# Image self-attention with residual, then a top-two mixture-of-experts feed-forward layer

A Trainium2 kernel in raw Bass, and a series of changes to it. Each change is traced through the code, then its result is given.

The kernel handles four images in two halves of 512 tokens. TensorE does the matmuls and transposes, ScalarE the exponentials, GELUs and many PSUM copies, VectorE the statistics, routing and gated sums, and GpSimd constants, powers and some subtractions. The expert layer runs as 32 units `g`, one per half, expert and hidden block: `layer1` fills `ps_z`, ScalarE writes GELU results into ring slots `g % RING`, and `layer2`, issued `LAG` units later, accumulates high and low float16 parts into `ps_y`. The eight PSUM banks are reused from stage to stage under different names. Each engine runs its own program, and only semaphore increments and `wait_ge` lines order one engine against another.

## The inputs

The reference program's inputs, by name, type and shape:

~~~text
x: float32 [4, 64, 16, 16]
L0_conv_wq: float32 [16, 64]
L0_conv_bq: float32 [16]
L0_conv_wk: float32 [16, 64]
L0_conv_bk: float32 [16]
L0_conv_wv: float32 [64, 64]
L0_conv_bv: float32 [64]
L0_ffn_Wr: float32 [64, 8]
L0_ffn_br: float32 [8]
L0_ffn_ln_g: float32 [8, 64]
L0_ffn_ln_b: float32 [8, 64]
L0_ffn_W1: float32 [8, 64, 256]
L0_ffn_b1: float32 [8, 256]
L0_ffn_W2: float32 [8, 256, 64]
L0_ffn_b2: float32 [8, 64]
~~~

## The kernel

This version passes the check below.

~~~python
from contextlib import ExitStack
import concourse.bass as bass
from concourse import mybir
F32 = mybir.dt.float32
F16 = mybir.dt.float16
U32 = mybir.dt.uint32
ALU = mybir.AluOpType
ACT = mybir.ActivationFunctionType
AX_X = mybir.AxisListType.X
P = 128
IMAGES, C, PIX = 4, 64, 256
D = 16
E, HID = 8, 256
HALVES = 2
IMG = IMAGES // HALVES
TOK = IMG * PIX
TILES = TOK // P
PT = PIX // P
J = HID // P
UNITS = E * J
CA = C + 1
EPS_C, EPS_T = 1e-6, 1e-5
SX = 2.0 ** 8
SW = 2.0 ** 8
SG = 2.0 ** -8
RING = 4
FFN_LOADS = 9
LAG = 3
def cast_on_act(g):
    return g % 4 != 3
def sub_on_pool(g):
    return g % 2 == 1
def count(which, g):
    return sum(1 for i in range(g + 1) if which(i))
def build_block(nc, x, wq, bq, wk, bk, wv, bv, wr, br, ln_g, ln_b, w1, b1, w2, b2, out):
    with ExitStack() as ctx:
        def sb(name, shape, dt=F32):
            return ctx.enter_context(nc.sbuf_tensor(name, shape, dt))
        def sem(name):
            return ctx.enter_context(nc.semaphore(name))
        banks = ctx.enter_context(nc.psum_tensor("banks", [P, 8, 512], F32))
        BK = [[banks[:, 4 * h + i, :] for i in range(4)] for h in range(HALVES)]
        ps_xT = [BK[h][0][:, 0:TILES * C].rearrange("p (t c) -> p t c", t=TILES) for h in range(HALVES)]
        ps_xn = [BK[h][1] for h in range(HALVES)]
        ps_G = [BK[h][2] for h in range(HALVES)]
        ps_V = [BK[h][3][:, 0:TILES * C].rearrange("p (t c) -> p t c", t=TILES) for h in range(HALVES)]
        ps_S = [[BK[h][i].rearrange("p (t m) -> p t m", t=PT) for i in range(IMG)] for h in range(HALVES)]
        ps_PT = [[BK[h][2 + i] for i in range(IMG)] for h in range(HALVES)]
        ps_O = [BK[h][0].rearrange("p (t c) -> p t c", t=TILES) for h in range(HALVES)]
        ps_F = [BK[h][1] for h in range(HALVES)]
        ps_L = [BK[h][2][:, 0:TILES * E].rearrange("p (t e) -> p t e", t=TILES) for h in range(HALVES)]
        ps_wT = [BK[h][3] for h in range(HALVES)]
        ps_B2 = [BK[h][2][:, 0:TILES * C].rearrange("p (t c) -> p t c", t=TILES) for h in range(HALVES)]
        ps_z = [BK[0][0], BK[0][1]]
        ps_y = [BK[0][2 + i].rearrange("p (t c) -> p t c", t=TILES) for i in range(2)]
        ps_out = [BK[1][h] for h in range(HALVES)]
        ps_AT = BK[0][2][0:CA, 0:CA]
        ps_WvT = BK[0][3][0:CA, 0:C]
        ps_gb = BK[1][3][:, 0:2 * E]
        ps_b1 = BK[1][3][:, 0:2 * UNITS].rearrange("p (k j e) -> p k j e", k=2, j=J)
        X = sb("X", [C, IMAGES, PIX])
        WqA = sb("WqA", [D, CA])
        WkA = sb("WkA", [D, CA])
        WvA = sb("WvA", [C, CA])
        WrF = sb("WrF", [P, E])
        WrS = sb("WrS", [P, E], F16)
        brB = sb("brB", [P, E])
        GB = sb("GB", [2 * E, P])
        gT = sb("gT", [P, 2 * E])
        b1R = sb("b1R", [E, HID])
        b1C = sb("b1C", [P, 2, J, E])
        b1S = sb("b1S", [P, J, E])
        b2F = sb("b2F", [E, C])
        b2S = sb("b2S", [E, C])
        W1F = sb("W1F", [P, E, HID])
        W1G = sb("W1G", [P, E, HID])
        W1S = sb("W1S", [P, E, J, P], F16)
        W2F = sb("W2F", [P, E, J, C])
        W2S = sb("W2S", [P, E, J, 2, C], F16)
        ident = sb("ident", [P, P])
        iota = sb("iota", [P, E])
        half = sb("half", [P, 2 * TILES])
        AT = sb("AT", [CA, CA])
        WvT = sb("WvT", [CA, C])
        def both(name, shape, dt=F32):
            return [sb(f"{name}{h}", shape, dt) for h in range(HALVES)]
        xT = both("xT", [P, TILES, C])
        st = both("st", [P, TILES, 6])
        mv = both("mv", [P, TILES, 2])
        base1 = both("base1", [P, TILES])
        rs1 = both("rs1", [P, TILES])
        XnT = both("XnT", [P, TILES, CA])
        XN = both("XN", [CA, TOK])
        GS = both("GS", [CA, TOK])
        VT = both("VT", [P, TILES, CA])
        nmax = both("nmax", [P, TILES])
        PR = both("PR", [P, TILES, PIX])
        PTs = both("PTs", [P, IMG, PT, PIX])
        rsum = both("rsum", [P, TILES])
        T = both("T", [P, TILES, C])
        st2 = both("st2", [P, TILES, 6])
        mv2 = both("mv2", [P, TILES, 2])
        base2 = both("base2", [P, 2, TILES])
        rs2 = both("rs2", [P, 2, TILES])
        rs2s = both("rs2s", [P, TILES])
        X2 = both("X2", [P, TILES, 2, C])
        XH = both("XH", [P, TOK], F16)
        XL = both("XL", [P, TOK], F16)
        inv2 = both("inv2", [P, TILES])
        ratio = both("ratio", [P, TILES])
        LG = both("LG", [P, TILES, E])
        top = both("top", [P, TILES, 8])
        topi = both("topi", [P, TILES, 8], U32)
        topf = both("topf", [P, TILES, 2])
        gap = both("gap", [P, TILES])
        th = both("th", [P, TILES])
        wab = both("wab", [P, 2, TILES])
        hot = both("hot", [P, 2, TILES, E])
        gate = both("gate", [P, TILES, E])
        part = both("part", [P, 2, TILES, E])
        gateT = both("gateT", [E, TOK])
        acc = both("acc", [P, TILES, 2, C])
        fin = both("fin", [P, TILES, C])
        OUT = both("OUT", [C, TOK])
        H32 = sb("H32", [P, RING, TOK])
        HH = sb("HH", [P, RING, TOK], F16)
        HL = sb("HL", [P, RING, TOK], F16)
        x_in = [sem(f"x_in{h}") for h in range(HALVES)]
        qkv_in = sem("qkv_in")
        ffn_in = sem("ffn_in")
        w1_in = [sem(f"w1_in{e}") for e in range(E // 2)]
        w2_in = sem("w2_in")
        out_done = [sem(f"out_done{h}") for h in range(HALVES)]
        pool_step = sem("pool_step")
        consts_ready = sem("consts_ready")
        vec_step = sem("vec_step")
        AT_ps = sem("AT_ps")
        WvT_ps = sem("WvT_ps")
        AT_ready = sem("AT_ready")
        WvT_ready = sem("WvT_ready")
        gT_ps = sem("gT_ps")
        gT_ready = sem("gT_ready")
        b1_ps = sem("b1_ps")
        b1_ready = sem("b1_ready")
        b2_ready = sem("b2_ready")
        Wr_ready = sem("Wr_ready")
        W1_scaled = sem("W1_scaled")
        W1_hi = sem("W1_hi")
        W1_ready = sem("W1_ready")
        W2_hi = sem("W2_hi")
        W2_ready = sem("W2_ready")
        xT_ps = sem("xT_ps")
        var1_ready = sem("var1_ready")
        rs1_ready = sem("rs1_ready")
        xnT_ready = sem("xnT_ready")
        xT_copied = sem("xT_copied")
        xn_ps = sem("xn_ps")
        xn_ready = sem("xn_ready")
        G_ps = sem("G_ps")
        G_ready = sem("G_ready")
        V_ps = sem("V_ps")
        V_ready = sem("V_ready")
        S_ps = sem("S_ps")
        nmax_ready = sem("nmax_ready")
        prob_ready = sem("prob_ready")
        PT_ps = sem("PT_ps")
        PT_act = sem("PT_act")
        PT_dve = sem("PT_dve")
        O_ps = sem("O_ps")
        var2_ready = sem("var2_ready")
        rs2_ready = sem("rs2_ready")
        rs2b_ready = sem("rs2b_ready")
        x2_ready = sem("x2_ready")
        F_ps = sem("F_ps")
        XH_ready = sem("XH_ready")
        XL_ready = sem("XL_ready")
        L_ps = sem("L_ps")
        gap_ready = sem("gap_ready")
        th_ready = sem("th_ready")
        gate_ready = sem("gate_ready")
        wT_ps = sem("wT_ps")
        gateT_ready = sem("gateT_ready")
        B2_ps = sem("B2_ps")
        acc_ready = sem("acc_ready")
        z_ready = sem("z_ready")
        h32_ready = sem("h32_ready")
        hh_act = sem("hh_act")
        hh_dve = sem("hh_dve")
        hl_pool = sem("hl_pool")
        hl_dve = sem("hl_dve")
        layer2_done = sem("layer2_done")
        y_used = sem("y_used")
        fin_ready = sem("fin_ready")
        out_ps = sem("out_ps")
        out_ready = sem("out_ready")
        block = ctx.enter_context(nc.Block())
        def wait_hh(eng, g):
            if cast_on_act(g):
                eng.wait_ge(hh_act, count(cast_on_act, g))
            else:
                eng.wait_ge(hh_dve, g + 1 - count(cast_on_act, g))
        def wait_hl(eng, g):
            if sub_on_pool(g):
                eng.wait_ge(hl_pool, count(sub_on_pool, g))
            else:
                eng.wait_ge(hl_dve, g + 1 - count(sub_on_pool, g))
        @block.sync
        def _(sp):
            for h in range(HALVES):
                sp.dma_start(X[:, IMG * h:IMG * (h + 1), :],
                             x[IMG * h:IMG * (h + 1)].rearrange("b c y z -> c b (y z)")).then_inc(x_in[h], 16)
            sp.dma_start(WqA[:, 0:C], wq).then_inc(qkv_in, 16)
            sp.dma_start(WqA[:, C:CA], bq.rearrange("(d a) -> d a", a=1)).then_inc(qkv_in, 16)
            sp.dma_start(WkA[:, 0:C], wk).then_inc(qkv_in, 16)
            sp.dma_start(WkA[:, C:CA], bk.rearrange("(d a) -> d a", a=1)).then_inc(qkv_in, 16)
            sp.dma_start(WvA[:, 0:C], wv).then_inc(qkv_in, 16)
            sp.dma_start(WvA[:, C:CA], bv.rearrange("(d a) -> d a", a=1)).then_inc(qkv_in, 16)
            for k in range(2):
                sp.dma_start(GB[0:E, C * k:C * k + C], ln_g).then_inc(ffn_in, 16)
                sp.dma_start(GB[E:2 * E, C * k:C * k + C], ln_b).then_inc(ffn_in, 16)
                sp.dma_start(WrF[C * k:C * k + C, :], wr).then_inc(ffn_in, 16)
            sp.dma_start(b1R[:, :], b1).then_inc(ffn_in, 16)
            sp.dma_start(b2F[:, :], b2).then_inc(ffn_in, 16)
            sp.dma_start(brB[:, :], br.rearrange("(a e) -> a e", a=1).broadcast_to([P, E])).then_inc(ffn_in, 16)
            for q in range(E // 2):
                for k in range(2):
                    sp.dma_start(W1F[C * k:C * k + C, 2 * q:2 * q + 2, :],
                                 w1[2 * q:2 * q + 2].rearrange("e d h -> d e h")).then_inc(w1_in[q], 16)
                if q == 0:
                    sp.dma_start(W2F[:, :, :, :].rearrange("p e j d -> p e (j d)"),
                                 w2.rearrange("e (p j) d -> p e (j d)", j=J)).then_inc(w2_in, 16)
            for h in range(HALVES):
                sp.wait_ge(out_ready, h + 1)
                sp.dma_start(out[IMG * h:IMG * (h + 1)].rearrange("b c y z -> c b (y z)"),
                             OUT[h][:, :].rearrange("c (b n) -> c b n", b=IMG)).then_inc(out_done[h], 16)
            for h in range(HALVES):
                sp.wait_ge(out_done[h], 16)
        @block.gpsimd
        def _(pool):
            nc.gpsimd.memset(ident[:, :], 0.0).then_inc(pool_step, 1)
            pool.wait_ge(pool_step, 1)
            nc.gpsimd.affine_select(out=ident[:, :], in_=ident[:, :], compare_op=ALU.not_equal, fill=1.0,
                                    base=0, pattern=[[-1, P]], channel_multiplier=1)\
                .then_inc(consts_ready, 1)
            nc.gpsimd.memset(half[:, :], -0.5).then_inc(consts_ready, 1)
            for h in range(HALVES):
                last = nc.gpsimd.memset(XnT[h][:, :, C:CA], 1.0)
            last.then_inc(consts_ready, 1)
            for h in range(HALVES):
                nc.gpsimd.memset(VT[h][:, :, C:CA], 1.0)
                nc.gpsimd.memset(acc[h][:, :, 1, :], 0.0)
            for e in range(E):
                last = nc.gpsimd.memset(iota[:, e:e + 1], float(e))
            last.then_inc(consts_ready, 1)
            for h in range(HALVES):
                pool.wait_ge(var1_ready, h + 1)
                if h == 0:
                    pool.wait_ge(consts_ready, 2)
                nc.gpsimd.tensor_tensor(rs1[h][:, :], base1[h][:, :], half[:, 0:TILES], ALU.pow)\
                    .then_inc(rs1_ready, 1)
            def scale_w1(q):
                pool.wait_ge(w1_in[q], 32)
                if q == 0:
                    pool.wait_ge(gT_ready, 1)
                es = slice(2 * q, 2 * q + 2)
                nc.gpsimd.tensor_tensor(W1G[:, es, :], W1F[:, es, :],
                                        gT[:, es].unsqueeze(2).broadcast_to([P, 2, HID]),
                                        ALU.mult).then_inc(W1_scaled, 1)
            scale_w1(0)
            scale_w1(1)
            for h in range(HALVES):
                pool.wait_ge(var2_ready, h + 1)
                nc.gpsimd.tensor_tensor(rs2[h][:, 0, :], base2[h][:, 0, :], half[:, 0:TILES], ALU.pow)\
                    .then_inc(rs2_ready, 1)
                nc.gpsimd.tensor_tensor(rs2[h][:, 1, :], base2[h][:, 1, :], half[:, 0:TILES], ALU.pow)\
                    .then_inc(rs2b_ready, 1)
            scale_w1(2)
            scale_w1(3)
            for g in range(HALVES * UNITS):
                if sub_on_pool(g):
                    r = g % RING
                    pool.wait_ge(h32_ready, g + 1)
                    wait_hh(pool, g)
                    if g >= RING:
                        pool.wait_ge(layer2_done, g - RING + 1)
                    nc.gpsimd.tensor_tensor(HL[:, r, :], H32[:, r, :], HH[:, r, :], ALU.subtract)\
                        .then_inc(hl_pool, 1)
        @block.scalar
        def _(act):
            act.wait_ge(AT_ps, 1)
            nc.scalar.copy(AT[:, :], ps_AT).then_inc(AT_ready, 1)
            act.wait_ge(WvT_ps, 1)
            nc.scalar.copy(WvT[:, :], ps_WvT).then_inc(WvT_ready, 1)
            for h in range(HALVES):
                act.wait_ge(xn_ps, h + 1)
                nc.scalar.copy(XN[h][:, :], ps_xn[h][0:CA, :]).then_inc(xn_ready, 1)
                act.wait_ge(xnT_ready, h + 1)
                nc.scalar.copy(xT[h][:, :, :], ps_xT[h]).then_inc(xT_copied, 1)
            for h in range(HALVES):
                act.wait_ge(G_ps, h + 1)
                nc.scalar.copy(GS[h][:, :], ps_G[h][0:CA, :]).then_inc(G_ready, 1)
            for h in range(HALVES):
                for i in range(IMG):
                    act.wait_ge(nmax_ready, IMG * h + i + 1)
                    for t in range(PT):
                        k = PT * i + t
                        last = nc.scalar.activation(PR[h][:, k, :], ps_S[h][i][:, t, :], ACT.Exp,
                                                    bias=nmax[h][:, k:k + 1])
                    last.then_inc(prob_ready, 1)
            for h in range(HALVES):
                act.wait_ge(PT_ps, IMG * h + 1)
                nc.scalar.copy(PTs[h][:, 0, :, :], ps_PT[h][0].rearrange("p (t n) -> p t n", t=PT))\
                    .then_inc(PT_act, 1)
            def split_w1(q):
                act.wait_ge(W1_scaled, q + 1)
                for e in range(2 * q, 2 * q + 2):
                    last = nc.scalar.copy(W1S[:, e, :, :], W1G[:, e, :].rearrange("p (m j) -> p j m", j=J))
                last.then_inc(W1_hi, 1)
            split_w1(0)
            act.wait_ge(w2_in, 16)
            nc.scalar.mul(W2S[:, :, :, 0, :], W2F[:, :, :, :], SW).then_inc(W2_hi, 1)
            split_w1(1)
            for h in range(HALVES):
                act.wait_ge(F_ps, h + 1)
                nc.scalar.copy(XH[h][:, :], ps_F[h]).then_inc(XH_ready, 1)
            for h in range(HALVES):
                act.wait_ge(gap_ready, h + 1)
                nc.scalar.activation(th[h][:, :], gap[h][:, :], ACT.Tanh, scale=0.5).then_inc(th_ready, 1)
                act.wait_ge(wT_ps, h + 1)
                nc.scalar.copy(gateT[h][:, :], ps_wT[h][0:E, :]).then_inc(gateT_ready, 1)
            split_w1(2)
            split_w1(3)
            def output(h):
                act.wait_ge(out_ps, h + 1)
                nc.scalar.copy(OUT[h][:, :], ps_out[h][0:C, :]).then_inc(out_ready, 1)
            act.wait_ge(b1_ready, 1)
            for g in range(HALVES * UNITS):
                e, j = (g % UNITS) // J, g % J
                r = g % RING
                if g == UNITS + 8:
                    output(0)
                act.wait_ge(z_ready, g + 1)
                if g >= RING:
                    wait_hl(act, g - RING)
                    act.wait_ge(layer2_done, g - RING + 1)
                if cast_on_act(g):
                    nc.scalar.activation(HH[:, r, :], ps_z[g % 2], ACT.Gelu, bias=b1S[:, j, e:e + 1],
                                         scale=1.0 / (SX * SW)).then_inc(hh_act, 1)
                nc.scalar.activation(H32[:, r, :], ps_z[g % 2], ACT.Gelu, bias=b1S[:, j, e:e + 1],
                                     scale=1.0 / (SX * SW)).then_inc(h32_ready, 1)
            output(1)
        @block.vector
        def _(dve):
            chain = [0]
            def step(ins):
                chain[0] += 1
                ins.then_inc(vec_step, 1)
                dve.wait_ge(vec_step, chain[0])
            def stats(src, s6, m2):
                for t in range(TILES):
                    last = nc.vector.bn_stats(s6[:, t, :], src[:, t, :])
                step(last)
                for t in range(TILES):
                    last = nc.vector.bn_aggr(m2[:, t, :], s6[:, t, :])
                step(last)
            for h in range(HALVES):
                dve.wait_ge(xT_ps, h + 1)
                stats(ps_xT[h], st[h], mv[h])
                nc.vector.tensor_scalar(base1[h][:, :], mv[h][:, :, 1], EPS_C, None, ALU.add)\
                    .then_inc(var1_ready, 1)
            dve.wait_ge(gT_ps, 1)
            nc.vector.tensor_scalar(gT[:, 0:E], ps_gb[:, 0:E], SW, None, ALU.mult)
            nc.vector.tensor_copy(gT[:, E:2 * E], ps_gb[:, E:2 * E]).then_inc(gT_ready, 1)
            for h in range(HALVES):
                dve.wait_ge(rs1_ready, h + 1)
                if h == 0:
                    dve.wait_ge(consts_ready, 3)
                for t in range(TILES):
                    last = nc.vector.tensor_scalar(XnT[h][:, t, 0:C], ps_xT[h][:, t, :], mv[h][:, t, 0:1],
                                                   rs1[h][:, t:t + 1], ALU.subtract, ALU.mult)
                last.then_inc(xnT_ready, 1)
            dve.wait_ge(ffn_in, 16 * FFN_LOADS)
            step(nc.vector.tensor_scalar(WrS[:, :], WrF[:, :], SW, None, ALU.mult))
            nc.vector.scalar_tensor_tensor(out=WrS[C:P, :], in0=WrF[C:P, :], scalar=SW, in1=WrS[C:P, :],
                                           op0=ALU.mult, op1=ALU.subtract).then_inc(Wr_ready, 1)
            nc.vector.tensor_scalar(b2S[:, :], b2F[:, :], 1.0 / SG, None, ALU.mult).then_inc(b2_ready, 1)
            for h in range(HALVES):
                dve.wait_ge(V_ps, h + 1)
                if h == 0:
                    dve.wait_ge(consts_ready, 4)
                nc.vector.tensor_copy(VT[h][:, :, 0:C], ps_V[h]).then_inc(V_ready, 1)
            for h in range(HALVES):
                for i in range(IMG):
                    dve.wait_ge(S_ps, IMG * h + i + 1)
                    nc.vector.tensor_reduce(nmax[h][:, PT * i:PT * i + PT], ps_S[h][i], AX_X, ALU.max,
                                            negate=True).then_inc(nmax_ready, 1)
            for h in range(HALVES):
                dve.wait_ge(PT_ps, IMG * h + 2)
                nc.vector.tensor_copy(PTs[h][:, 1, :, :], ps_PT[h][1].rearrange("p (t n) -> p t n", t=PT))\
                    .then_inc(PT_dve, 1)
            def rest_w1(q):
                dve.wait_ge(W1_hi, q + 1)
                for e in range(2 * q, 2 * q + 2):
                    last = nc.vector.tensor_tensor(W1S[C:P, e, :, :],
                                                   W1G[C:P, e, :].rearrange("p (m j) -> p j m", j=J),
                                                   W1S[C:P, e, :, :], ALU.subtract)
                last.then_inc(W1_ready, 1)
            for h in range(HALVES):
                dve.wait_ge(O_ps, h + 1)
                step(nc.vector.reciprocal(rsum[h][:, :], ps_O[h][:, :, C]))
                dve.wait_ge(xT_copied, h + 1)
                for t in range(TILES):
                    last = nc.vector.scalar_tensor_tensor(out=T[h][:, t, :], in0=ps_O[h][:, t, 0:C],
                                                          scalar=rsum[h][:, t:t + 1], in1=xT[h][:, t, :],
                                                          op0=ALU.mult, op1=ALU.add)
                step(last)
                stats(T[h], st2[h], mv2[h])
                nc.vector.tensor_scalar(base2[h][:, 0, :], mv2[h][:, :, 1], 1.0 + EPS_T, EPS_T * EPS_T,
                                        ALU.mult, ALU.add)
                nc.vector.tensor_scalar(base2[h][:, 1, :], mv2[h][:, :, 1], EPS_T, None, ALU.add)\
                    .then_inc(var2_ready, 1)
            rest_w1(0)
            for h in range(HALVES):
                dve.wait_ge(rs2_ready, h + 1)
                step(nc.vector.tensor_scalar(rs2s[h][:, :], rs2[h][:, 0, :], SX, None, ALU.mult))
                for t in range(TILES):
                    last = nc.vector.tensor_scalar(X2[h][:, t, :, :],
                                                   T[h][:, t, :].unsqueeze(1).broadcast_to([P, 2, C]),
                                                   mv2[h][:, t, 0:1],
                                                   rs2s[h][:, t:t + 1], ALU.subtract, ALU.mult)
                last.then_inc(x2_ready, 1)
            dve.wait_ge(W2_hi, 1)
            nc.vector.scalar_tensor_tensor(out=W2S[:, :, :, 1, :].rearrange("p e j d -> p (e j) d"),
                                           in0=W2F[:, :, :, :].rearrange("p e j d -> p (e j) d"), scalar=SW,
                                           in1=W2S[:, :, :, 0, :].rearrange("p e j d -> p (e j) d"),
                                           op0=ALU.mult, op1=ALU.subtract).then_inc(W2_ready, 1)
            for h in range(HALVES):
                dve.wait_ge(XH_ready, h + 1)
                nc.vector.tensor_tensor(XL[h][:, :], ps_F[h], XH[h][:, :], ALU.subtract).then_inc(XL_ready, 1)
            rest_w1(1)
            dve.wait_ge(b1_ps, 1)
            step(nc.vector.tensor_copy(b1C[:, :, :, :], ps_b1))
            nc.vector.tensor_tensor(b1S[:, :, :], b1C[:, 0, :, :], b1C[:, 1, :, :], ALU.add).then_inc(b1_ready, 1)
            for h in range(HALVES):
                dve.wait_ge(rs2b_ready, h + 1)
                step(nc.vector.reciprocal(inv2[h][:, :], rs2s[h][:, :]))
                step(nc.vector.scalar_tensor_tensor(out=ratio[h][:, :], in0=rs2[h][:, 1, :], scalar=1.0 / SW,
                                                    in1=inv2[h][:, :], op0=ALU.mult, op1=ALU.mult))
                dve.wait_ge(L_ps, h + 1)
                for t in range(TILES):
                    last = nc.vector.scalar_tensor_tensor(out=LG[h][:, t, :], in0=ps_L[h][:, t, :],
                                                          scalar=ratio[h][:, t:t + 1], in1=brB[:, :],
                                                          op0=ALU.mult, op1=ALU.add)
                step(last)
                for t in range(TILES):
                    last = nc.vector.max(top[h][:, t, :], LG[h][:, t, :])
                step(last)
                nc.vector.tensor_tensor(gap[h][:, :], top[h][:, :, 0], top[h][:, :, 1], ALU.subtract)\
                    .then_inc(gap_ready, 1)
                for t in range(TILES):
                    last = nc.vector.max_index(topi[h][:, t, :], top[h][:, t, :], LG[h][:, t, :])
                step(last)
                step(nc.vector.tensor_copy(topf[h][:, :, :], topi[h][:, :, 0:2]))
                for k in range(2):
                    last = nc.vector.tensor_tensor(hot[h][:, k, :, :],
                                                   iota[:, :].unsqueeze(1).broadcast_to([P, TILES, E]),
                                                   topf[h][:, :, k:k + 1].broadcast_to([P, TILES, E]),
                                                   ALU.is_equal)
                dve.wait_ge(th_ready, h + 1)
                for k in range(2):
                    last = nc.vector.tensor_scalar(wab[h][:, k, :], th[h][:, :], (0.5 - k) * SG, 0.5 * SG,
                                                   ALU.mult, ALU.add)
                step(last)
                for k in range(2):
                    last = nc.vector.tensor_tensor(part[h][:, k, :, :], hot[h][:, k, :, :],
                                                   wab[h][:, k, :].unsqueeze(2).broadcast_to([P, TILES, E]),
                                                   ALU.mult)
                step(last)
                nc.vector.tensor_tensor(gate[h][:, :, :], part[h][:, 0, :, :], part[h][:, 1, :, :], ALU.add)\
                    .then_inc(gate_ready, 1)
            for h in range(HALVES):
                dve.wait_ge(B2_ps, h + 1)
                if h == 0:
                    dve.wait_ge(consts_ready, 4)
                nc.vector.tensor_tensor(acc[h][:, :, 0, :], T[h][:, :, :], ps_B2[h], ALU.add)\
                    .then_inc(acc_ready, 1)
            rest_w1(2)
            rest_w1(3)
            def gated_sum(s):
                h, e = s // E, s % E
                dve.wait_ge(layer2_done, J * (s + 1))
                if e > 0:
                    dve.wait_ge(y_used, s)
                else:
                    dve.wait_ge(acc_ready, h + 1)
                for t in range(TILES):
                    a = acc[h][:, t, :, :].rearrange("p k c -> p (k c)")
                    last = nc.vector.scalar_tensor_tensor(out=a, in0=ps_y[s % 2][:, t, :],
                                                          scalar=gate[h][:, t, e:e + 1], in1=a,
                                                          op0=ALU.mult, op1=ALU.add)
                last.then_inc(y_used, 1)
                if e == E - 1:
                    dve.wait_ge(y_used, s + 1)
                    nc.vector.tensor_tensor(fin[h][:, :, :], acc[h][:, :, 0, :], acc[h][:, :, 1, :], ALU.add)\
                        .then_inc(fin_ready, 1)
            for g in range(HALVES * UNITS):
                r = g % RING
                if not (cast_on_act(g) and sub_on_pool(g)):
                    dve.wait_ge(h32_ready, g + 1)
                if not cast_on_act(g):
                    nc.vector.tensor_copy(HH[:, r, :], H32[:, r, :]).then_inc(hh_dve, 1)
                if not sub_on_pool(g):
                    wait_hh(dve, g)
                    if g >= RING:
                        dve.wait_ge(layer2_done, g - RING + 1)
                    nc.vector.tensor_tensor(HL[:, r, :], H32[:, r, :], HH[:, r, :], ALU.subtract)\
                        .then_inc(hl_dve, 1)
                if g > LAG + 1 and (g - LAG) % J == J - 1:
                    gated_sum((g - LAG) // J - 1)
            for s in range((HALVES * UNITS - LAG) // J - 1, HALVES * E):
                gated_sum(s)
        @block.tensor
        def _(pe):
            pe.wait_ge(consts_ready, 1)
            for h in range(HALVES):
                pe.wait_ge(x_in[h], 16)
                for t in range(TILES):
                    last = nc.tensor.transpose(ps_xT[h][:, t, :], X[:, IMG * h + t // PT, P * (t % PT):P * (t % PT) + P],
                                               ident[0:C, 0:C])
                last.then_inc(xT_ps, 1)
            pe.wait_ge(qkv_in, 16 * 6)
            nc.tensor.matmul(ps_AT, WkA[:, :], WqA[:, :], start=True, stop=True).then_inc(AT_ps, 1)
            nc.tensor.transpose(ps_WvT, WvA[:, :], ident[0:C, 0:C]).then_inc(WvT_ps, 1)
            pe.wait_ge(ffn_in, 16 * FFN_LOADS)
            nc.tensor.transpose(ps_gb, GB[:, :], ident[0:2 * E, 0:2 * E]).then_inc(gT_ps, 1)
            for h in range(HALVES):
                pe.wait_ge(xnT_ready, h + 1)
                for t in range(TILES):
                    last = nc.tensor.transpose(ps_xn[h][0:CA, P * t:P * t + P], XnT[h][:, t, :], ident[:, :])
                last.then_inc(xn_ps, 1)
            pe.wait_ge(AT_ready, 1)
            pe.wait_ge(WvT_ready, 1)
            pe.wait_ge(gT_ready, 1)
            for h in range(HALVES):
                pe.wait_ge(xn_ready, h + 1)
                nc.tensor.matmul(ps_G[h][0:CA, :], AT[:, :], XN[h][:, :], start=True, stop=True).then_inc(G_ps, 1)
                for t in range(TILES):
                    last = nc.tensor.matmul(ps_V[h][:, t, :], XN[h][:, P * t:P * t + P], WvT[:, :],
                                            start=True, stop=True)
                last.then_inc(V_ps, 1)
            for h in range(HALVES):
                pe.wait_ge(G_ready, h + 1)
                pe.wait_ge(xT_copied, h + 1)
                for i in range(IMG):
                    for t in range(PT):
                        k = PT * i + t
                        last = nc.tensor.matmul(ps_S[h][i][:, t, :], XN[h][:, P * k:P * k + P],
                                                GS[h][:, PIX * i:PIX * i + PIX], start=True, stop=True)
                    last.then_inc(S_ps, 1)
            for h in range(HALVES):
                pe.wait_ge(V_ready, h + 1)
                for i in range(IMG):
                    pe.wait_ge(prob_ready, IMG * h + i + 1)
                    for t in range(PT):
                        for m in range(PT):
                            c = PIX * m + P * t
                            last = nc.tensor.transpose(ps_PT[h][i][:, c:c + P], PR[h][:, PT * i + t, P * m:P * m + P],
                                                       ident[:, :])
                    last.then_inc(PT_ps, 1)
            for h in range(HALVES):
                for i in range(IMG):
                    if i == 0:
                        pe.wait_ge(PT_act, h + 1)
                    else:
                        pe.wait_ge(PT_dve, h + 1)
                    for t in range(PT):
                        for m in range(PT):
                            last = nc.tensor.matmul(ps_O[h][:, PT * i + t, 0:CA], PTs[h][:, i, m, P * t:P * t + P],
                                                    VT[h][:, PT * i + m, :], start=(m == 0), stop=(m == PT - 1))
                last.then_inc(O_ps, 1)
            for h in range(HALVES):
                pe.wait_ge(x2_ready, h + 1)
                for t in range(TILES):
                    last = nc.tensor.transpose(ps_F[h][:, P * t:P * t + P],
                                               X2[h][:, t, :, :].rearrange("p k c -> p (k c)"), ident[:, :])
                last.then_inc(F_ps, 1)
            for q in range(E // 2):
                pe.wait_ge(w1_in[q], 32)
            for e in range(E):
                for j in range(J):
                    nc.tensor.matmul(ps_b1[:, 0, j, e:e + 1], W1F[0:C, e, :].rearrange("p (m j) -> p j m", j=J)[:, j, :],
                                     gT[0:C, E + e:E + e + 1], start=True, stop=True)
            for j in range(J):
                last = nc.tensor.transpose(ps_b1[:, 1, j, :], b1R[:, :].rearrange("e (m j) -> e j m", j=J)[:, j, :],
                                           ident[0:E, 0:E])
            last.then_inc(b1_ps, 1)
            for h in range(HALVES):
                pe.wait_ge(XL_ready, h + 1)
                if h == 0:
                    pe.wait_ge(Wr_ready, 1)
                for t in range(TILES):
                    nc.tensor.matmul(ps_L[h][:, t, :], XH[h][:, P * t:P * t + P], WrS[:, :], start=True, stop=False)
                    last = nc.tensor.matmul(ps_L[h][:, t, :], XL[h][:, P * t:P * t + P], WrS[:, :],
                                            start=False, stop=True)
                last.then_inc(L_ps, 1)
            pe.wait_ge(b1_ready, 1)
            for h in range(HALVES):
                pe.wait_ge(gate_ready, h + 1)
                for t in range(TILES):
                    last = nc.tensor.transpose(ps_wT[h][0:E, P * t:P * t + P], gate[h][:, t, :], ident[:, :])
                last.then_inc(wT_ps, 1)
            pe.wait_ge(b2_ready, 1)
            for h in range(HALVES):
                pe.wait_ge(gateT_ready, h + 1)
                for t in range(TILES):
                    last = nc.tensor.matmul(ps_B2[h][:, t, :], gateT[h][:, P * t:P * t + P], b2S[:, :],
                                            start=True, stop=True)
                last.then_inc(B2_ps, 1)
            def layer1(g):
                h, e, j = g // UNITS, (g % UNITS) // J, g % J
                pe.wait_ge(W1_ready, e // 2 + 1)
                if g >= 2:
                    pe.wait_ge(h32_ready, g - 1)
                nc.tensor.matmul(ps_z[g % 2], W1S[:, e, j, :], XH[h][:, :], start=True, stop=False)
                nc.tensor.matmul(ps_z[g % 2], W1S[:, e, j, :], XL[h][:, :], start=False, stop=True)\
                    .then_inc(z_ready, 1)
            def layer2(g):
                e, j, s = (g % UNITS) // J, g % J, g // J
                if j == 0 and s >= 2:
                    pe.wait_ge(y_used, s - 1)
                wait_hh(pe, g)
                wait_hl(pe, g)
                for t in range(TILES):
                    hh = HH[:, g % RING, P * t:P * t + P]
                    hl = HL[:, g % RING, P * t:P * t + P]
                    nc.tensor.matmul(ps_y[s % 2][:, t, :], hh, W2S[:, e, j, :, :],
                                     start=(j == 0 and t == 0), stop=False, skip_group_check=True)
                    last = nc.tensor.matmul(ps_y[s % 2][:, t, 0:C], hl, W2S[:, e, j, 0, :],
                                            start=False, stop=(j == J - 1), skip_group_check=True)
                last.then_inc(layer2_done, 1)
            def final(h):
                pe.wait_ge(fin_ready, h + 1)
                for t in range(TILES):
                    last = nc.tensor.transpose(ps_out[h][0:C, P * t:P * t + P], fin[h][:, t, :], ident[:, :])
                last.then_inc(out_ps, 1)
            pe.wait_ge(W2_ready, 1)
            pe.wait_ge(acc_ready, HALVES)
            for g in range(HALVES * UNITS + LAG):
                if g < HALVES * UNITS:
                    layer1(g)
                if g >= LAG:
                    layer2(g - LAG)
                if g == UNITS + LAG + 4:
                    final(0)
            final(1)
_INS = ['x', 'L0_conv_wq', 'L0_conv_bq', 'L0_conv_wk', 'L0_conv_bk', 'L0_conv_wv', 'L0_conv_bv',
        'L0_ffn_Wr', 'L0_ffn_br', 'L0_ffn_ln_g', 'L0_ffn_ln_b', 'L0_ffn_W1', 'L0_ffn_b1', 'L0_ffn_W2',
        'L0_ffn_b2']
_OUTS = [((4, 64, 16, 16), 'float32')]
def kernel(**inputs):
    import numpy as _np
    import concourse.bacc as _bacc
    from concourse import mybir as _mybir
    from concourse.bass_utils import run_bass_kernel_spmd as _run
    nc = _bacc.Bacc("TRN2", target_bir_lowering=False, num_devices=1)
    arrays, args = {}, []
    for name in _INS:
        a = _np.ascontiguousarray(inputs[name])
        arrays[f"in_{name}_dram"] = a
        args.append(nc.dram_tensor(f"in_{name}_dram", a.shape, _mybir.dt.from_np(a.dtype), kind="ExternalInput").ap())
    for i, (shape, dtype) in enumerate(_OUTS):
        dt = _mybir.dt.from_np(_np.dtype(dtype))
        args.append(nc.dram_tensor(f"out_{i}_dram", shape, dt, kind="ExternalOutput").ap())
    build_block(nc, *args)
    r = _run(nc, [arrays], core_ids=[0])
    got = tuple(r.results[0][f"out_{i}_dram"] for i in range(len(_OUTS)))
    return got[0]
~~~

## The check

Each version is built for the chip and then run in the instruction-level simulator with its race detector on. The run must end, and the outputs must be finite and agree with the reference within bounds. A version can fail by a data race (a PSUM bank conflict among them), a semaphore race, a deadlock, NaN or inf, wrong values, a read of memory that it has not written, or a refusal by the build. The simulator fills memory that was never written with NaN and refuses most reads of bytes that still belong to an earlier tile.

## Change 1, to the kernel above

~~~diff
--- before.py
+++ after.py
@@ -539,7 +539,6 @@
                     last = nc.tensor.transpose(ps_xn[h][0:CA, P * t:P * t + P], XnT[h][:, t, :], ident[:, :])
                 last.then_inc(xn_ps, 1)
             pe.wait_ge(AT_ready, 1)
-            pe.wait_ge(WvT_ready, 1)
             pe.wait_ge(gT_ready, 1)
             for h in range(HALVES):
                 pe.wait_ge(xn_ready, h + 1)
~~~

The change removes the TensorE wait on `WvT_ready` that stood ahead of the loop computing `ps_G` and `ps_V`. Two things are to be checked: whether the ScalarE copy into `WvT` is complete before the first `ps_V` matmul reads `WvT`, and whether ScalarE's read of `ps_WvT` is over before `ps_V[0]` is written in the same bank.

ScalarE's program opens with `nc.scalar.copy(AT[:, :], ps_AT)`, then `nc.scalar.copy(WvT[:, :], ps_WvT)`, then the copy into `XN[0]` that raises `xn_ready`. TensorE reads `WvT` only in the eight `ps_V` matmuls, all behind `pe.wait_ge(xn_ready, h + 1)`. The Trainium skill's page "PSUM — Partial Sum Buffer" gives ScalarE a strict FIFO queue and says that an increment attached to an engine instruction fires on completion. The `WvT` copy, second in that queue, is therefore over when the `XN[0]` copy, third in it, brings `xn_ready` to 1.

`ps_WvT` is `BK[0][3][0:CA, 0:C]`, and `ps_V[0]` takes the first 256 columns of the same bank. The only reader of `ps_WvT` is that second ScalarE copy, and the first `ps_V[0]` matmul stands behind `xn_ready` at 1, so the read precedes the write.

The other shared banks keep printed guards. `AT_ready` covers `ps_AT` in `BK[0][2]`, where `ps_G[0]` lands, and `gT_ready` covers `ps_gb` in `BK[1][3]`, where `ps_V[1]` lands.

Verdict: it passes the check.

Result: the version passed the check.

## Change 2, to the kernel above

~~~diff
--- before.py
+++ after.py
@@ -255,7 +255,7 @@
             for h in range(HALVES):
                 pool.wait_ge(var1_ready, h + 1)
                 if h == 0:
-                    pool.wait_ge(consts_ready, 2)
+                    pool.wait_ge(consts_ready, 4)
                 nc.gpsimd.tensor_tensor(rs1[h][:, :], base1[h][:, :], half[:, 0:TILES], ALU.pow)\
                     .then_inc(rs1_ready, 1)
             def scale_w1(q):
~~~

The change raises the GpSimd wait ahead of the first `rs1` power from `consts_ready` 2 to `consts_ready` 4. Two things are to be checked: whether all four `consts_ready` increments come from instructions that can finish without passing this wait, and whether the `half` memset is complete before the `ALU.pow` instruction reads `half`.

The increments of `consts_ready` come from the `affine_select` on `ident`, the memset of `half`, the second `XnT` memset and the last of the eight `iota` memsets. All four stand above the `rs1` loop in GpSimd's own program, and the only wait among them is `pool.wait_ge(pool_step, 1)`, met by the first `ident` memset. None depends on a line below the raised wait, so the count reaches 4. The `var1_ready` wait in front of it needs VectorE's statistics, which need `xT_ps`, which needs only `consts_ready` at 1 and the `x_in` loads.

The `half` memset contributes exactly one increment, and there are four in all. A count of 4 cannot be reached without it, so `half` is complete before the first `ALU.pow`. The power for `h` = 1 comes later in the same program, behind the same wait.

Other engines wait for `consts_ready` at 1, 3 and 4. A `wait_ge` takes nothing from the semaphore, so those thresholds are met exactly as they were.

Verdict: it passes the check.

Result: the version passed the check.

## Change 3, to the kernel above

~~~diff
--- before.py
+++ after.py
@@ -337,7 +337,7 @@
             for g in range(HALVES * UNITS):
                 e, j = (g % UNITS) // J, g % J
                 r = g % RING
-                if g == UNITS + 8:
+                if g == UNITS + LAG + 6:
                     output(0)
                 act.wait_ge(z_ready, g + 1)
                 if g >= RING:
~~~

The change moves ScalarE's call of `output(0)` from iteration `UNITS + 8` to iteration `UNITS + LAG + 6`. Two things are to be checked: whether `final(0)` can raise `out_ps` without needing any ScalarE result issued after `output(0)`, and whether `ps_out[0]` keeps its contents until the later copy into `OUT[0]` has read it.

With `UNITS` = 16 and `LAG` = 3, `output(0)` now stands ahead of unit 25, so ScalarE has issued units 0 to 24 before it. TensorE calls `final(0)` at `g` = 23, behind `layer1(23)` and `layer2(20)`. `layer1(23)` needs `h32_ready` at 22, which is unit 21. `layer2(20)` has `s` = 10 and needs `y_used` at 9, from `gated_sum(8)`, which VectorE runs at `g` = 22 after `h32_ready` at 23, unit 22. `fin_ready` at 1 follows `gated_sum(7)`, at VectorE's `g` = 20. No result past unit 22 is needed, so `out_ps` can rise.

Unit 24 waits for `z_ready` at 25, from `layer1(24)`, which comes directly behind `final(0)` and waits for no unit past 22. No circle forms.

`ps_out[0]` is `BK[1][0]`. From `final(0)` on, TensorE writes `ps_z` and `ps_y`, which are the four banks of `BK[0]`, and `ps_out[1]`, which is `BK[1][1]`. Nothing writes `BK[1][0]` again, so the later copy into `OUT[0]` finds it intact.

Verdict: it passes the check.

Result: the version passed the check.

## Change 4, on top of change 1

~~~diff
--- before.py
+++ after.py
@@ -54,10 +54,10 @@
         ps_z = [BK[0][0], BK[0][1]]
         ps_y = [BK[0][2 + i].rearrange("p (t c) -> p t c", t=TILES) for i in range(2)]
         ps_out = [BK[1][h] for h in range(HALVES)]
-        ps_AT = BK[0][2][0:CA, 0:CA]
-        ps_WvT = BK[0][3][0:CA, 0:C]
-        ps_gb = BK[1][3][:, 0:2 * E]
-        ps_b1 = BK[1][3][:, 0:2 * UNITS].rearrange("p (k j e) -> p k j e", k=2, j=J)
+        ps_AT = BK[0][0][0:CA, 0:CA]
+        ps_WvT = BK[0][1][0:CA, 0:C]
+        ps_gb = BK[0][2][:, 0:2 * E]
+        ps_b1 = BK[0][3][:, 0:2 * UNITS].rearrange("p (k j e) -> p k j e", k=2, j=J)
         X = sb("X", [C, IMAGES, PIX])
         WqA = sb("WqA", [D, CA])
         WkA = sb("WkA", [D, CA])
@@ -517,8 +517,8 @@
                         .then_inc(hl_dve, 1)
                 if g > LAG + 1 and (g - LAG) % J == J - 1:
                     gated_sum((g - LAG) // J - 1)
-            for s in range((HALVES * UNITS - LAG) // J - 1, HALVES * E):
-                gated_sum(s)
+            gated_sum(HALVES * E - 2)
+            gated_sum(HALVES * E - 1)
         @block.tensor
         def _(pe):
             pe.wait_ge(consts_ready, 1)
@@ -535,6 +535,8 @@
             nc.tensor.transpose(ps_gb, GB[:, :], ident[0:2 * E, 0:2 * E]).then_inc(gT_ps, 1)
             for h in range(HALVES):
                 pe.wait_ge(xnT_ready, h + 1)
+                if h == 0:
+                    pe.wait_ge(WvT_ready, 1)
                 for t in range(TILES):
                     last = nc.tensor.transpose(ps_xn[h][0:CA, P * t:P * t + P], XnT[h][:, t, :], ident[:, :])
                 last.then_inc(xn_ps, 1)
~~~

The change moves `ps_AT`, `ps_WvT`, `ps_gb` and `ps_b1` to other banks, adds a `WvT_ready` wait before the `ps_xn` transposes, and replaces the closing `gated_sum` loop with two calls. Two things are to be checked: whether `ps_xT[0]` has no reader left when `ps_AT` is written in `BK[0][0]`, and whether `gated_sum` runs once for every `s`.

TensorE transposes `X` into `ps_xT[0]`, the first 256 columns of `BK[0][0]`, and raises `xT_ps`. VectorE then runs four `bn_stats` on that bank. The matmul into `ps_AT`, now `BK[0][0][0:CA, 0:CA]`, comes next on TensorE after both halves' transposes. Up to there TensorE has waited on `consts_ready`, the two `x_in` and `qkv_in` at 96, raised by GpSimd and by DMAs. No VectorE increment is among them, so the matmul may write the bank while `bn_stats` reads it. The Trainium skill's PSUM page says two engines on one bank and quadrant collide and are not arbitrated.

The contents are lost too. `XnT[0]` is computed after `gT_ps`, raised behind that matmul, and so reads `ps_xT[0]` with columns 0 to 64 overwritten on partitions 0 to 64.

At the other place, the loop calls `gated_sum` at even `g` from 6 to 30, giving `s` = 0 to 12, and the closing calls are 14 and 15. Without 13, `y_used` stops at 13 and `gated_sum(14)` waits for 14. That deadlock lies at the end; the write to `BK[0][0]` is met first.

Verdict: it fails with a data race.

Result: the version failed with a data race.

~~~text
PsumBankConflict: PSUM bank conflict (core 0): PE WRITE(banks) and the earlier DVE READ(banks) both use PSUM bank 0, partitions 0-31, and nothing orders them: the earlier instruction is DVE instruction #4 and engine PE is only synchronized with DVE instructions through #0. Two engines may not access one 2048-byte PSUM bank within the same 32-partition quadrant at the same time, reads included and whether or not their bytes overlap (here partitions 0-127 on DVE and 0-64 on PE): the bank is one single-ported RAM per partition and the hardware does not arbitrate. On trn2 the NEFF runs to completion and NRT reports TRAINIUM_NC_ERROR_TYPE_PSUM_COLLISION (NRT_EXEC_COMPLETED_WITH_ERR, code 1004), a colliding read can return corrupted data and a colliding Activation or DVE write is mostly dropped; measured for every pairing of a PE write, an Activation read or write and a DVE read or write in one block, clean across quadrants and across banks. Order the two with a semaphore wait, or put them on different banks. (neuron-cc's scheduler fences such pairs, in a pass concourse does not run; Tile serializes the accesses to each PSUM bank.)
[cut]
~~~

## Change 5, to the kernel above

~~~diff
--- before.py
+++ after.py
@@ -248,7 +248,6 @@
             last.then_inc(consts_ready, 1)
             for h in range(HALVES):
                 nc.gpsimd.memset(VT[h][:, :, C:CA], 1.0)
-                nc.gpsimd.memset(acc[h][:, :, 1, :], 0.0)
             for e in range(E):
                 last = nc.gpsimd.memset(iota[:, e:e + 1], float(e))
             last.then_inc(consts_ready, 1)
~~~

The change removes the GpSimd memset that sets `acc[h][:, :, 1, :]` to zero. Two things are to be checked: whether every element of `acc[h]` that `gated_sum` reads has been written beforehand, and whether `consts_ready` reaching 4 still covers the memsets of `VT` and `iota` for the engines that wait on it.

`acc[h]` has shape `[P, TILES, 2, C]`, so each tile `t` holds two planes of 64 elements. VectorE fills plane 0 with `nc.vector.tensor_tensor(acc[h][:, :, 0, :], T[h][:, :, :], ps_B2[h], ALU.add)`. Ahead of `gated_sum`, plane 1 was set only by the removed memset. In `gated_sum`, `a = acc[h][:, t, :, :].rearrange("p k c -> p (k c)")` spans both planes and is passed as `in1=a` as well as `out=a`. The first such instruction, `s` = 0 and `t` = 0 on `acc[0]`, reads 128 elements per partition, 64 of which no instruction has written. The waits on `layer2_done` and `acc_ready` are met, but of `acc[0]` they order the write of plane 0 alone.

`consts_ready` still gets four increments, the last from the `iota` memset that stands behind both `VT` memsets in GpSimd's program, so that place holds.

The fault reaches the output. Plane 1 collects the products with the low half of `W2S`, and `fin` adds it to plane 0, so on a chip the leftover SBUF bytes would be summed into the result.

Verdict: it reads memory that it has not written, or goes out of bounds.

Result: the version read memory that it had not written, or went out of bounds.

~~~text
RuntimeError: Attempt to read data for sbuf tensor acc0 (id: 100) accessed memory that's partially uninitialized
~~~

## Change 6, to the kernel above

~~~diff
--- before.py
+++ after.py
@@ -535,6 +535,8 @@
             nc.tensor.transpose(ps_gb, GB[:, :], ident[0:2 * E, 0:2 * E]).then_inc(gT_ps, 1)
             for h in range(HALVES):
                 pe.wait_ge(xnT_ready, h + 1)
+                if h == 0:
+                    pe.wait_ge(WvT_ready, 1)
                 for t in range(TILES):
                     last = nc.tensor.transpose(ps_xn[h][0:CA, P * t:P * t + P], XnT[h][:, t, :], ident[:, :])
                 last.then_inc(xn_ps, 1)
~~~

The change adds a TensorE wait on `WvT_ready` before the first `ps_xn` transposes and keeps the later wait on the same semaphore. Two things are to be checked: whether ScalarE can raise `WvT_ready` without needing anything TensorE issues after the new wait, and whether the later `WvT_ready` wait can still be met with the semaphore's single increment.

ScalarE's first four lines are `act.wait_ge(AT_ps, 1)`, the copy into `AT`, `act.wait_ge(WvT_ps, 1)` and the copy into `WvT` that raises `WvT_ready`. TensorE raises `AT_ps` with the matmul into `ps_AT` and `WvT_ps` with the transpose into `ps_WvT`. Both are issued above the `ps_xn` loop, after `qkv_in` reaches 96 from six loads of 16 on a queue that has not yet waited for anything. ScalarE therefore raises `WvT_ready` without any instruction below the new wait.

The wait in front of it, on `xnT_ready`, also looks only backwards. VectorE needs `xT_ps` and `gT_ps`, raised above the loop, together with `rs1_ready` and `consts_ready` at 3 from GpSimd.

`WvT_ready` is incremented once, and no printed line lowers it. `wait_ge` tests for a value of at least 1 and takes nothing away, so after the first wait the semaphore still stands at 1. The second wait, ahead of the `ps_G` and `ps_V` loop, is then met at once, and the order of all other instructions is unchanged.

Verdict: it passes the check.

Result: the version passed the check.
